# A change to a kernel

A Trainium2 kernel in raw Bass. Each change is traced through the code before it is run; then its result is given, and at the end why.

## The kernel

This version passes the check below. Parts that the changes do not touch are left out, as marked.

~~~python
from contextlib import ExitStack
import concourse.bass as bass
from concourse import mybir
F32 = mybir.dt.float32
BF16 = mybir.dt.bfloat16
I32 = mybir.dt.int32
ALU = mybir.AluOpType
ACT = mybir.ActivationFunctionType
AX_X = mybir.AxisListType.X
P = 128
SLOTS = 6
DEEP = 9
WIDE = 12
BANKS = 3
TILES = 4
GROUP = TILES * P
# ... lines 17 to 20 left out
TAGS = 8
def pipelined(engine, count, stages, slots=SLOTS, start=0, newest_last=False):
# ... lines 23 to 43 left out
def wait(engine, semaphore, value):
    if isinstance(value, int) and value <= 0:
        return
    engine.wait_ge(semaphore, value)
def gnn_kernel(nc, x, src, dst, edge_attr, edge_type, Wq, Wk, Wv, Wek, Wev, Wexp, Wout, bout, W_rel, attn, out):
    N, D = x.shape
    E = src.shape[0]
    H0, HE = Wexp.shape
    R, H1, two_hd = attn.shape
# ... lines 53 to 56 left out
    WINDOWS = -(-N // P)
    LAST = N - (WINDOWS - 1) * P
    COLS = -(-E // (P * TILES)) * TILES
    TAIL = E - (P - 1) * COLS
    IN_GROUPS = COLS // TILES
    FULL = TAIL // TILES
    GROUPS = (E + WINDOWS * (GROUP - 1)) // GROUP
    NPOS = GROUPS * GROUP
    RUN = NPOS // P
    KV = 2 * D
    PAY = D + TAGS
    SROW = HE + TAGS
    FEAT = D + H1
    YROW = FEAT + 4
    ZROW = H1 + 4
# ... lines 72 to 78 stand in the diff
    alphas = nc.dram_tensor("alphas", [NPOS, ZROW], F32).ap()
    names = [0]
    def sb(stack, shape, dtype=F32):
        names[0] += 1
        return stack.enter_context(nc.sbuf_tensor(f"sb{names[0]}", list(shape), dtype))
    def ps(stack, shape, dtype=F32):
        names[0] += 1
        return stack.enter_context(nc.psum_tensor(f"ps{names[0]}", list(shape), dtype))
    spent = []
    def sem(name):
        names[0] += 1
        spent.append(nc.alloc_semaphore(f"{name}_{names[0]}"))
        return spent[-1]
# ... lines 92 to 98 left out
    whole = ExitStack()
    x_sb = sb(whole, [P, WINDOWS, D])
    ident = sb(whole, [P, P])
    ident_bf = sb(whole, [P, P], BF16)
    ones = sb(whole, [P, P])
    before = sb(whole, [P, P])
    after = sb(whole, [P, P])
    count1 = sb(whole, [P, P])
    count8 = sb(whole, [P, P, 2 * TILES], BF16)
    count4 = sb(whole, [P, KEYS2, TILES], BF16)
    count0 = sb(whole, [P, R])
    row1 = sb(whole, [P, R])
    base1 = sb(whole, [P, WINDOWS])
# ... lines 112 to 138 stand in the diff
                for t in (ident, ident_bf):
                    pool.affine_select(out=t[:, :], in_=t[:, :], compare_op=ALU.not_equal, fill=1.0, base=0,
                                       pattern=[[-1, P]], channel_multiplier=1)
                pool.affine_select(out=before[:, :], in_=before[:, :], compare_op=ALU.is_ge, fill=1.0, base=0,
                                   pattern=[[-1, P]], channel_multiplier=1)
                pool.affine_select(out=after[:, :], in_=after[:, :], compare_op=ALU.is_ge, fill=1.0, base=0,
                                   pattern=[[1, P]], channel_multiplier=-1)
                for t, pattern, base, step in ((count1, [[1, P]], 1, 0), (count8, [[1, P], [0, 2 * TILES]], 1, 0),
                                               (count4, [[1, KEYS2], [0, TILES]], 1, 0),
# ... lines 148 to 180 stand in the diff
                    instruction.then_inc(step, 1)
                    dve.wait_ge(step, done[0])
                s, d, t = (i[:, :] for i in ids)
# ... lines 184 to 190 stand in the diff
                then(v.tensor_scalar(part[:, :], s, P - 1, None, ALU.bitwise_and))
                then(v.tensor_scalar(col(LO1), part[:, :], 1.0, None, ALU.add))
                then(v.tensor_scalar(part[:, :], s, 7, None, ALU.arith_shift_right))
                then(v.tensor_scalar(hi1[:, :], part[:, :], 1.0, None, ALU.add))
                v.scalar_tensor_tensor(col(KEY1), col(TYPE), float(P), col(LO1), ALU.mult, ALU.add)
                then(v.tensor_scalar(part[:, :], d, P - 1, None, ALU.bitwise_and))
                then(v.tensor_scalar(col(DLO1), part[:, :], 1.0, None, ALU.add))
                then(v.tensor_scalar(part[:, :], d, 7, None, ALU.arith_shift_right))
                then(v.tensor_scalar(scratch[:, :], part[:, :], float(R), 1.0, ALU.mult, ALU.add))
# ... lines 200 to 202 left out
    def layernorm_relu_input(hn):
        with ExitStack() as st:
# ... lines 205 to 208 left out
            step = sem("step")
# ... lines 210 to 212 left out
            with nc.Block() as block:
                @block.vector
                def _(dve):
                    done = [0]
                    def then(instruction):
                        done[0] += 1
                        instruction.then_inc(step, 1)
                        dve.wait_ge(step, done[0])
# ... lines 221 to 223 left out
                    then(v.tensor_scalar(stat[:, :], stat[:, :], 1.0 / D, None, ALU.mult))
                    then(v.tensor_tensor(hn[:, :, :], x_sb[:, :, :], over, ALU.subtract))
                    then(v.tensor_tensor(square[:, :, :], hn[:, :, :], hn[:, :, :], ALU.mult))
                    v.tensor_reduce(spread[:, :], square[:, :, :], AX_X, ALU.add).then_inc(summed, 1)
                    dve.wait_ge(rooted, 1)
                    then(v.reciprocal(stat[:, :], spread[:, :]))
                    v.tensor_tensor(hn[:, :, :], hn[:, :, :], over, ALU.mult)
                @block.scalar
                def _(act):
# ... lines 233 to 247 stand in the diff
        turned_copied = sem("turned_copied")
# ... lines 249 to 254 stand in the diff
                for n, w in enumerate((Wq, Wk, Wv)):
                    sp.dma_start(w_qkv[:, n, :], w).then_inc(weights, 16)
                def store(i, slot, turn):
                    sp.wait_ge(taken, i + 1)
                    sp.dma_start(kv_table[bass.ds(i * P, P), :], kv[:, slot, :]).then_inc(stored[slot], 16)
# ... lines 260 to 265 stand in the diff
                    wait(act, turned, i - SLOTS + 1)
                    nc.scalar.activation(h[:, slot, :], hn[:, bass.ds(i, 1), :].rearrange("p a d -> p (a d)"),
                                         ACT.Relu).then_inc(relu_done, 1)
                def copy_turned(i, slot, turn):
# ... lines 270 to 343 stand in the diff
                        for j in range(TILES):
                            first = isinstance(i, int) and i == 0 and j == 0
                            final = isinstance(i, int) and i == IN_GROUPS - 1 and j == TILES - 1
# ... lines 347 to 353 stand in the diff
        edges_of = sb(st, [P, WINDOWS])
        whole_groups = sb(st, [P, WINDOWS], I32)
# ... lines 356 to 370 stand in the diff
                pool.iota(group_no[:, :], pattern=[[1, GROUPS]], base=0, channel_multiplier=0,
                          allow_small_or_imprecise_dtypes=True).then_inc(numbered, 1)
            @block.tensor
            def _(pe):
                for n, (count, keys, _, _, _, _) in enumerate(sorts):
                    wait(pe, used, n)
# ... lines 377 to 382 stand in the diff
                def then(instruction):
                    done[0] += 1
                    instruction.then_inc(step, 1)
                    dve.wait_ge(step, done[0])
                v = nc.vector
                dve.wait_ge(numbered, 1)
                v.memset(zero_w[:, :], 0.0)
                for n, (_, keys, per, base, window, clear) in enumerate(sorts):
                    dve.wait_ge(summed, n + 1)
                    then(v.tensor_copy(total[:, 0:keys], ps_total[:, 0:keys]))
                    by_window = total[:, 0:keys].rearrange("p (w k) -> p w k", k=per)
                    then(v.tensor_reduce(edges_of[:, :], by_window, AX_X, ALU.add))
                    then(v.tensor_scalar(whole_groups[:, :], edges_of[:, :], float(GROUP - 1), None, ALU.add))
                    then(v.tensor_scalar(whole_groups[:, :], whole_groups[:, :], GROUP.bit_length() - 1, None,
                                         ALU.arith_shift_right))
                    then(v.tensor_copy(groups_of[:, :], whole_groups[:, :]))
                    then(v.tensor_tensor_scan(groups_upto[:, :], groups_of[:, :], zero_w[:, :], 0.0, ALU.add, ALU.add))
                    offset = column[:, 0:keys].rearrange("p (w k) -> p w k", k=per)
                    then(v.tensor_tensor(offset[:, :, 0], groups_upto[:, :], groups_of[:, :], ALU.subtract))
                    then(v.tensor_scalar(offset[:, :, 0], offset[:, :, 0], float(GROUP), None, ALU.mult))
# ... lines 403 to 417 stand in the diff
        return engine.value_load(window[0:1, bass.ds(i, 1)], min_val=0, max_val=WINDOWS - 1)
    PARTS = 48
    cut = (P - 1) // 16 * 16
    spare = TAIL % TILES
    assert spare > 0
    edges_of_partition = edge_attr[0:(P - 1) * COLS, :].rearrange("(p c) d -> p c d", p=P - 1)
    def load_edges(sp, rows, loaded, scattered):
        def whole_group(i, slot, turn):
            wait(sp, scattered[slot], 64 * turn)
            sp.dma_start(rows[:, slot, :, 0:D],
                         bass.AP(edge_attr.tensor, i * (TILES * D), [[COLS * D, P], [D, TILES], [1, D]])
                         ).then_inc(loaded[slot], PARTS)
        def cut_group(i, slot, turn):
            wait(sp, scattered[slot], 64 * turn)
            here = bass.ds(i * TILES, TILES)
            sp.dma_start(rows[0:cut, slot, :, 0:D], edges_of_partition[0:cut, here, :]).then_inc(loaded[slot], 16)
            sp.dma_start(rows[cut:P - 1, slot, :, 0:D],
                         edges_of_partition[cut:P - 1, here, :]).then_inc(loaded[slot], 16)
            sp.dma_start(rows[P - 1:P, slot, 0:spare, 0:D],
                         edge_attr[E - spare:E, :].unsqueeze(0)).then_inc(loaded[slot], 16)
        pipelined(sp, FULL, [whole_group])
        pipelined(sp, IN_GROUPS, [cut_group], start=FULL)
    def clear_groups(engine, groups, which, part, cleared):
# ... lines 441 to 464 stand in the diff
        at = (j % HALF) * KEYS2 if n else HALF * KEYS2 + (j % HALF) * WINDOWS
        return tables[:, j // HALF, at:at + (KEYS2 if n else WINDOWS)]
    with ExitStack() as st:
        base = sb(st, [P, BANK])
        rows = sb(st, [P, SLOTS, TILES, PAY])
        low = sb(st, [P, SLOTS, 2, TILES], BF16)
        high = sb(st, [P, SLOTS, 2, TILES], BF16)
        hot = sb(st, [P, SLOTS, P, 2 * TILES], BF16)
        hot_hi = [sb(st, [P, SLOTS, n, TILES], BF16) for n in (WINDOWS, KEYS2)]
        hot_t = sb(st, [P, BANKS, 2, TILES, P])
        table = sb(st, [P, BANKS, 2, BANK])
        same = sb(st, [P, 2, TILES, P])
# ... lines 477 to 486 left out
        loaded = [sem(f"loaded{s}") for s in range(SLOTS)]
# ... lines 488 to 490 left out
        hot_ready = sem("hot_ready")
# ... lines 492 to 502 left out
        with nc.Block() as block:
            @block.sync
            def _(sp):
                load_edges(sp, rows, loaded, scattered)
            @block.gpsimd
            def _(pool):
                def scatter(i, slot, turn):
                    pool.wait_ge(index_ready, i + 1)
                    pool.wait_ge(loaded[slot], PARTS * (turn + 1))
# ... lines 512 to 518 left out
                for s in range(SLOTS):
                    pool.wait_ge(scattered[s], 64 * len(range(s, IN_GROUPS, SLOTS)))
            @block.scalar
            def _(act):
                a = nc.scalar
                def tag(i, slot, turn):
# ... lines 525 to 529 left out
                    a.activation(high[:, slot, 0, :], hi1[:, bass.ds(i * TILES, TILES)], ACT.Copy).then_inc(tagged, 1)
                def copies(i, slot, turn):
                    act.wait_ge(hot_turned, i + 1)
                    wait(act, looked_up, i - BANKS + 1)
                    a.activation(hot_t[:, slot % BANKS, :, :, :], ps_hot_t[:, :, :, :], ACT.Copy).then_inc(hot_copied, 1)
                    act.wait_ge(table_grown, i + 1)
                    a.activation(table[:, slot % BANKS, :, :], ps_table[:, :, 0:BANK], ACT.Copy).then_inc(table_copied, 1)
                pipelined(act, IN_GROUPS, [tag, None, copies])
            @block.tensor
            def _(pe):
# ... lines 540 to 545 left out
                def turn_and_grow(i, slot, turn):
                    pe.wait_ge(hot_ready, i + 1)
# ... lines 548 to 586 left out
            def _(dve):
# ... lines 588 to 594 left out
                def one_hots(i, slot, turn):
# ... lines 596 to 599 left out
                    last.then_inc(hot_ready, 1)
                def ranks_of(n, key, i, slot):
                    for j in range(TILES):
                        last = v.scalar_tensor_tensor(same[:, n, j, :], ps_keys[n][:, j, :],
                                                      rows[:, slot, j, D + key:D + key + 1], after[:, :],
                                                      ALU.is_equal, ALU.mult,
                                                      accum_out=rank[:, slot, n, j:j + 1])
# ... lines 607 to 613 left out
                def find(i, slot, turn):
                    dve.wait_ge(looked_up, i + 1)
                    for n, width in enumerate((WINDOWS, KEYS2)):
                        for j in range(TILES):
                            last = v.scalar_tensor_tensor(picked[n][:, j, :], table_part(ps_found, n, j), 1.0,
                                                          hot_hi[n][:, slot, :, j], ALU.mult, ALU.mult,
                                                          accum_out=found[:, slot, n, j:j + 1])
                    last.then_inc(found_read, 1)
                def add_ranks(i, slot, turn):
                    dve.wait_ge(found_read, i + 1)
                    dve.wait_ge(ranked, i + 1)
                    v.tensor_tensor(spot[:, slot, :, :], found[:, slot, :, :], rank[:, slot, :, :],
                                    ALU.add).then_inc(spot_ready, 1)
                def keep_positions(i, slot, turn):
                    dve.wait_ge(spot_ready, i + 1)
                    v.tensor_scalar(rows[:, slot, :, D + SPOT2], spot[:, slot, 1, :], 1.0, None, ALU.add)
                    v.tensor_tensor(index[:, slot, :], spot[:, slot, 0, :], nowhere[:, slot, :],
                                    ALU.add).then_inc(index_ready, 1)
# ... lines 632 to 636 left out
    with ExitStack() as st:
# ... lines 638 to 641 left out
        kv = sb(st, [P, DEEP, TILES, KV])
# ... lines 643 to 654 left out
        weights = sem("weights")
        loaded = [sem(f"loaded{s}") for s in range(DEEP)]
        fetched = [gpsimd_dma_sem(f"fetched{s}") for s in range(DEEP)]
        stored = [sem(f"stored{s}") for s in range(DEEP)]
# ... lines 659 to 674 left out
        with nc.Block() as block:
            @block.sync
            def _(sp):
                sp.dma_start(w_e[:, 0, :], Wek).then_inc(weights, 16)
                sp.dma_start(w_e[:, 1, :], Wev).then_inc(weights, 16)
                for h in range(H0):
                    width = D // H0
                    sp.dma_start(w_exp[h * width:(h + 1) * width, :],
                                 Wexp[h:h + 1, :].to_broadcast([width, HE])).then_inc(weights, 16)
                def load(i, slot, turn):
# ... lines 685 to 687 left out
                    sp.dma_start(rows[:, slot, :, :].rearrange("p j c -> p (j c)"),
                                 by_src_g[bass.ds(i, 1), :, :].rearrange("a p c -> (a p) c")
                                 ).then_inc(loaded[slot], 16)
                pipelined(sp, GROUPS, [load], DEEP)
            @block.gpsimd
            def _(pool):
                def fetch(i, slot, turn):
                    pool.wait_ge(target_ready, i + 1)
                    wait(pool, stored[slot], 32 * turn)
                    wait(pool, product_ready, i - DEEP + 1)
                    pool.sem_inc(begun, 1)
                    for j in range(TILES):
                        pool.indirect_dma_start(
                            kv[:, slot, j, :], None, kv_table[:, :],
                            bass.IndirectOffsetOnAxis(ap=target[:, slot, j:j + 1], axis=0)).then_inc(fetched[slot], 16)
                pipelined(pool, GROUPS, [fetch], DEEP)
            @block.scalar
            def _(act):
                a = nc.scalar
                def early(i, slot, turn):
                    act.wait_ge(loaded[slot], 16 * (turn + 1))
                    wait(act, fetched[slot], 64 * turn)
                    a.activation(target[:, slot, :], rows[:, slot, :, D + DST], ACT.Copy).then_inc(target_ready, 1)
                    wait(act, pick_spread, i - DEEP + 1)
                    a.activation(source[:, slot, :], rows[:, slot, :, D + LO1], ACT.Copy).then_inc(source_ready, 1)
                    wait(act, stored[slot], 32 * turn)
                    a.activation(scored[:, slot, :, HE:SROW], rows[:, slot, :, D:PAY], ACT.Copy).then_inc(tags_copied, 1)
                def copy_edges(i, slot, turn):
                    act.wait_ge(edge_turned, i + 1)
                    wait(act, edge_projected, i - BANKS + 1)
                    a.activation(edge_t[:, slot % BANKS, :], ps_edge_t[:, :], ACT.Copy).then_inc(edge_copied, 1)
                def late(i, slot, turn):
                    act.wait_ge(product_turned, i + 1)
                    wait(act, score_ready, i - BANKS + 1)
                    a.activation(product_t[:, slot % BANKS, :], ps_product_t[:, :], ACT.Copy).then_inc(product_copied, 1)
# ... lines 723 to 726 left out
                def store(i, slot, turn):
                    act.wait_ge(kv_ready, i + 1)
                    act.dma_start(values_g[bass.ds(i, 1), :, :, :].rearrange("a p j c -> (a p) j c"),
                                 kv[:, slot, :, D:KV]).then_inc(stored[slot], 16)
                    act.wait_ge(score_copied, i + 1)
                    act.wait_ge(tags_copied, i + 1)
                    act.dma_start(scores_g[bass.ds(i, 1), :, :].rearrange("a p c -> (a p) c"),
                                 scored[:, slot, :, :].rearrange("p j c -> p (j c)")).then_inc(stored[slot], 16)
                pipelined(act, GROUPS, [early, None, None, copy_edges, None, late, keep_scores, store], DEEP)
                for s in range(DEEP):
                    act.wait_ge(stored[s], 32 * len(range(s, GROUPS, DEEP)))
            @block.vector
            def _(dve):
                v = nc.vector
                def choose(i, slot, turn):
                    dve.wait_ge(pick_spread, i + 1)
                    wait(dve, q_fetched, i - BANKS + 1)
                    v.tensor_scalar(pick[:, slot % BANKS, :], ps_pick[:, :], row1[:, 0:1], None,
                                    ALU.is_equal).then_inc(pick_ready, 1)
                def combine(i, slot, turn):
                    dve.wait_ge(fetched[slot], 64 * (turn + 1))
                    dve.wait_ge(edge_projected, i + 1)
                    v.tensor_tensor(kv[:, slot, :, :], kv[:, slot, :, :], ps_kv[:, :, :], ALU.add).then_inc(kv_ready, 1)
# ... lines 750 to 752 left out
                    v.tensor_tensor(product[:, slot % BANKS, :, :], kv[:, slot, :, 0:D], ps_q[:, :, :],
                                    ALU.mult).then_inc(product_ready, 1)
                pipelined(dve, GROUPS, [choose, combine], DEEP)
            @block.tensor
            def _(pe):
                pe.wait_ge(weights, (2 + H0) * 16)
# ... lines 759 to 769 left out
                def project(i, slot, turn):
# ... lines 771 to 800 left out
    def segment_softmax(table, width, heads, seg, self_minus, beside=None):
        in_runs = table.rearrange("(p t) c -> p t c", p=P)
        flat = table.rearrange("(p t) c -> p (t c)", p=P)
        with ExitStack() as st:
# ... lines 805 to 822 left out
            loaded = sem("loaded")
            stored = sem("stored")
            step = sem("step")
# ... lines 826 to 838 left out
            with nc.Block() as block:
                @block.sync
                def _(sp):
                    sp.dma_start(data[:, :, :].rearrange("p t c -> p (t c)"), flat).then_inc(loaded, 16)
                    sp.wait_ge(filled, 1)
                    sp.dma_start(seg_before[1:P, :], in_runs[0:P - 1, RUN - 1, seg:seg + 1],
                                 allow_slow_non_contiguous=True).then_inc(loaded, 16)
                    sp.dma_start(seg_behind[0:P - 1, :], in_runs[1:P, 0, seg:seg + 1],
                                 allow_slow_non_contiguous=True).then_inc(loaded, 16)
                    sp.wait_ge(weights_ready, heads)
                    sp.dma_start(flat, data[:, :, :].rearrange("p t c -> p (t c)")).then_inc(stored, 16)
                    sp.wait_ge(stored, 16)
# ... lines 851 to 853 left out
                    def then(instruction):
                        done[0] += 1
                        instruction.then_inc(pool_step, 1)
                        pool.wait_ge(pool_step, done[0])
# ... lines 858 to 890 left out
                def _(act):
                    if beside:
                        beside(act)
                    for h in range(heads):
                        act.wait_ge(shifted, h + 1)
                        nc.scalar.activation(data[:, :, h], data[:, :, h], ACT.Exp).then_inc(exponent, 1)
# ... lines 897 to 899 left out
                    def then(instruction):
                        done[0] += 1
                        instruction.then_inc(step, 1)
                        dve.wait_ge(step, done[0])
# ... lines 904 to 967 left out
    def weighted_sums(total, value_groups, weight_groups, width, heads, lo, window):
        with ExitStack() as st:
# ... lines 970 to 973 left out
            loaded = [sem(f"loaded{s}") for s in range(WIDE)]
# ... lines 975 to 979 left out
            cleared = sem("cleared")
            with nc.Block() as block:
                @block.sync
                def _(sp):
                    def load(i, slot, turn):
                        wait(sp, summed, i - WIDE + 1)
                        sp.dma_start(value[:, slot, :, :], value_groups(i)).then_inc(loaded[slot], 16)
                    pipelined(sp, GROUPS, [load], WIDE)
                @block.scalar
                def _(act):
                    def load_weights(i, slot, turn):
                        if slot % 2 == 0:
                            pair = 1 if isinstance(i, int) and i == GROUPS - 1 else 2
                            wait(act, summed, i - WIDE + 2)
                            act.dma_start(weight[:, slot:slot + pair, :],
                                          weight_groups[bass.ds(i, pair), :, :].rearrange("a p c -> p a c")
                                          ).then_inc(weights_loaded[slot // 2], 16)
                    pipelined(act, GROUPS, [load_weights], WIDE)
                @block.gpsimd
                def _(pool):
                    def weigh(i, slot, turn):
                        pool.wait_ge(loaded[slot], 16 * (turn + 1))
                        pool.wait_ge(weights_loaded[slot // 2], 16 * (turn + 1))
                        by_head = value[:, slot, :, :].rearrange("p j (h d) -> p j h d", h=heads)
                        pool.tensor_tensor(by_head, by_head,
                                           weight[:, slot, :].rearrange("p (j c) -> p j c", j=TILES)[:, :, 0:heads].unsqueeze(3)
                                           .to_broadcast([P, TILES, heads, D // heads]), ALU.mult).then_inc(weighted, 1)
                    pipelined(pool, GROUPS, [weigh], WIDE)
                @block.vector
                def _(dve):
# ... lines 1010 to 1020 left out
                    def add(i, slot, turn):
# ... lines 1022 to 1041 left out
        for part in range(2):
# ... lines 1043 to 1048 left out
    with ExitStack() as sums:
# ... lines 1050 to 1053 left out
        with ExitStack() as st:
# ... lines 1055 to 1058 left out
            ps_t = [ps(st, [P, 512]) for _ in range(BANKS)]
            ps_out = [ps(st, [P, 512]) for _ in range(BANKS)]
            weights = sem("weights")
            copied = sem("copied")
            turned = sem("turned")
            turned_copied = sem("turned_copied")
            projected = sem("projected")
            added = sem("added")
            with nc.Block() as block:
                @block.sync
                def _(sp):
                    sp.dma_start(w_out[:, :], Wout).then_inc(weights, 16)
                    sp.dma_start(b_out[:, :], bout.rearrange("(a d) -> a d", a=1)).then_inc(weights, 16)
                @block.scalar
                def _(act):
# ... lines 1074 to 1077 left out
                    def copy_turned(i, slot, turn):
# ... lines 1079 to 1083 left out
                def _(pe):
# ... lines 1085 to 1089 left out
                    def project(i, slot, turn):
                        pe.wait_ge(turned_copied, i + 1)
                        wait(pe, added, i - BANKS + 1)
                        nc.tensor.matmul(ps_out[slot % BANKS][:, 0:D], rows_t[:, slot, :], w_out[:, :], start=True, stop=False)
                        nc.tensor.matmul(ps_out[slot % BANKS][:, 0:D], ones[0:1, :], b_out[:, :], start=False,
                                         stop=True).then_inc(projected, 1)
                    pipelined(pe, WINDOWS, [turn_rows, project])
                @block.vector
                def _(dve):
                    def add(i, slot, turn):
                        dve.wait_ge(projected, i + 1)
                        here = x_sb[:, bass.ds(i, 1), :].rearrange("p a d -> p (a d)")
                        nc.vector.tensor_tensor(here, here, ps_out[slot % BANKS][:, 0:D], ALU.add).then_inc(added, 1)
                    pipelined(dve, WINDOWS, [add])
    with ExitStack() as st:
        hn = sb(st, [P, WINDOWS, D])
# ... lines 1106 to 1109 left out
        h_t = sb(st, [P, SLOTS, P])
        product = sb(st, [P, 2, R * H1, HD1])
        ps_t = [ps(st, [P, 512]) for _ in range(BANKS)]
        ps_feat = [ps(st, [P, R, D]) for _ in range(BANKS)]
        weights = sem("weights")
        relu_done = sem("relu_done")
        turned = sem("turned")
        turned_copied = sem("turned_copied")
        projected = sem("projected")
# ... lines 1119 to 1121 left out
        with nc.Block() as block:
            @block.sync
            def _(sp):
                for r in range(R):
                    sp.dma_start(w_all[:, r, :], W_rel[r, :, :]).then_inc(weights, 16)
                sp.dma_start(attn_all[:, :, :].rearrange("p a b -> p (a b)"),
                             attn.rearrange("(o a) b c -> o (a b c)", o=1).to_broadcast([P, R * H1 * 2 * HD1])
                             ).then_inc(weights, 16)
            @block.scalar
            def _(act):
                def rectify(i, slot, turn):
# ... lines 1133 to 1135 left out
                def copy_turned(i, slot, turn):
# ... lines 1137 to 1145 left out
            def _(pe):
                pe.wait_ge(weights, (R + 1) * 16)
                def turn_h(i, slot, turn):
                    pe.wait_ge(relu_done, i + 1)
                    wait(pe, turned_copied, i - BANKS + 1)
                    nc.tensor.transpose(ps_t[slot % BANKS][:, 0:P], h[:, slot, :], ident[:, :]).then_inc(turned, 1)
                def project(i, slot, turn):
                    pe.wait_ge(turned_copied, i + 1)
                    wait(pe, kept, i - BANKS + 1)
                    wait(pe, scored, i - BANKS + 1)
                    nc.tensor.matmul(ps_feat[slot % BANKS][:, :, :].rearrange("p r d -> p (r d)"), h_t[:, slot, :],
                                     w_all[:, :, :].rearrange("p r d -> p (r d)"), start=True,
                                     stop=True).then_inc(projected, 1)
                pipelined(pe, WINDOWS, [turn_h, project])
# ... lines 1160 to 1177 left out
    with ExitStack() as st:
# ... lines 1179 to 1186 left out
        loaded = [sem(f"loaded{s}") for s in range(SLOTS)]
# ... lines 1188 to 1199 left out
            def _(sp):
                def load(i, slot, turn):
                    wait(sp, tags_kept, i - SLOTS + 1)
                    wait(sp, index_ready, i - SLOTS + 1)
                    wait(sp, sources_spread, i - SLOTS + 1)
                    sp.dma_start(tag_rows[:, slot, :, :].rearrange("p j c -> p (j c)"),
                                 scores_g[bass.ds(i, 1), :, :].rearrange("a p c -> (a p) c")).then_inc(loaded[slot], 16)
                pipelined(sp, GROUPS, [load], SLOTS)
# ... lines 1208 to 1279 left out
    with ExitStack() as st:
# ... lines 1281 to 1288 left out
        both = sb(st, [P, DEEP, TILES, H1])
# ... lines 1290 to 1294 left out
        loaded = [sem(f"loaded{s}") for s in range(DEEP)]
        stored = [sem(f"stored{s}") for s in range(DEEP)]
# ... lines 1297 to 1306 left out
            def _(sp):
                def load(i, slot, turn):
                    wait(sp, result_ready, i - DEEP + 1)
                    wait(sp, tags_kept, i - DEEP + 1)
                    sp.dma_start(rows[:, slot, :, :],
                                 by_dst_rows[bass.ds(i, 1), :, :, D:YROW].rearrange("a p j c -> (a p) j c")
                                 ).then_inc(loaded[slot], 16)
                pipelined(sp, GROUPS, [load], DEEP)
# ... lines 1315 to 1395 left out
    with ExitStack() as st:
# ... lines 1397 to 1401 left out
        stored = sem("stored")
        with nc.Block() as block:
            @block.vector
            def _(dve):
                nc.vector.tensor_tensor(total[:, :, :], total[:, :, :], x_sb[:, :, :], ALU.add).then_inc(added, 1)
            @block.sync
            def _(sp):
                sp.wait_ge(added, 1)
                sp.dma_start(out[0:(WINDOWS - 1) * P, :].rearrange("(w p) d -> p w d", p=P),
                             total[:, 0:WINDOWS - 1, :]).then_inc(stored, 16)
                sp.dma_start(out[(WINDOWS - 1) * P:N, :], total[0:LAST, WINDOWS - 1, :]).then_inc(stored, 16)
                sp.wait_ge(stored, 32)
# ... lines 1414 to 1432 left out
~~~

## The check

Each version is built for the chip and then run in the instruction-level simulator with its race detector on. The run must end, and the outputs must be finite and agree with the reference within bounds. A version can fail by a data race, a semaphore race, a deadlock, NaN or inf, wrong values, a read of memory that it has not written, or a refusal by the build. The simulator fills memory that was never written with NaN and refuses most reads of bytes that still belong to an earlier tile. The race detector takes semaphore waits and drains, with what follows from them, as order. Queue order serves between TensorE's matmuls and transposes, except in the row-tile case below; on another engine it does not order a compute instruction's write after an earlier compute instruction's read, whatever the distance. It also counts as data races, when nothing orders them, two engines on one PSUM bank and 32-partition quadrant, reads included; two matmuls from different row tiles of one tiling mode into one bank and quadrant; and two Pool instructions in which different Q7 cores both read or both write the same 16 partitions, the cores being counted from each operand's start partition. A wait on an engine's compute instruction covers its earlier compute instructions. Most reads of SBUF or PSUM bytes last written under another tensor's name are refused, padding included.

## Change 1, to the kernel above

~~~diff
--- before.py
+++ after.py
@@ -72,7 +72,7 @@
     KEYS2 = WINDOWS * R
     assert HE == 8 and R == 4 and H1 == 4 and D == P and YROW == PAY
     kv_table = nc.dram_tensor("kv_table", [WINDOWS * P, KV], F32).ap()
-    by_src = nc.dram_tensor("by_src", [NPOS + WINDOWS * GROUP, PAY], F32).ap()
+    by_src = nc.dram_tensor("by_src", [NPOS, PAY], F32).ap()
     values = nc.dram_tensor("values", [NPOS, D], F32).ap()
     scores = nc.dram_tensor("scores", [NPOS, SROW], F32).ap()
     by_dst = nc.dram_tensor("by_dst", [NPOS + WINDOWS * GROUP, YROW], F32).ap()
@@ -112,27 +112,60 @@
     base2 = sb(whole, [P, KEYS2])
     window1 = sb(whole, [1, GROUPS], I32)
     window2 = sb(whole, [1, GROUPS], I32)
-    clear1 = sb(whole, [1, 2 * WINDOWS], I32)
     clear2 = sb(whole, [1, 2 * WINDOWS], I32)
     zeros = sb(whole, [P, TILES * PAY])
+    tables0 = ExitStack()
+    q_sb = sb(tables0, [P, WINDOWS, D])
+    edges = ExitStack()
+    tags = sb(edges, [P, COLS, TAGS])
+    hi1 = sb(edges, [P, COLS])
+    by_src_g = by_src.rearrange("(g p j) c -> g p (j c)", p=P, j=TILES)
+    CLEAR = 11
+    assert GROUPS % CLEAR == 0
+    counts = ExitStack()
+    hn = sb(counts, [P, WINDOWS, D])
+    TAIL_PARTS = 14
+    assert TAIL % TAIL_PARTS == 0
+    x_pad = P // 2
+    assert LAST >= x_pad
     with ExitStack() as st:
+        ids = [sb(st, [P, COLS], I32) for _ in range(3)]
+        part = sb(st, [P, COLS], I32)
+        scratch = sb(st, [P, COLS])
         cleared = sem("cleared")
-        loaded = sem("loaded")
+        x_cleared = sem("x_cleared")
+        x_loaded = sem("x_loaded")
+        ids_loaded = sem("ids_loaded")
         made = sem("made")
+        step = sem("step")
         with nc.Block() as block:
-            @block.vector
-            def _(dve):
-                nc.vector.memset(x_sb[:, :, :], 0.0).then_inc(cleared, 1)
-                nc.vector.memset(ones[:, :], 1.0)
             @block.sync
             def _(sp):
-                sp.wait_ge(cleared, 1)
-                sp.dma_start(x_sb[:, 0:WINDOWS - 1, :],
-                             x[0:(WINDOWS - 1) * P, :].rearrange("(w p) d -> p w d", p=P)).then_inc(loaded, 16)
-                sp.dma_start(x_sb[0:LAST, WINDOWS - 1, :], x[(WINDOWS - 1) * P:N, :]).then_inc(loaded, 16)
-                sp.wait_ge(loaded, 32)
+                sp.wait_ge(cleared, 3)
+                for t, given in zip(ids, (src, dst, edge_type)):
+                    sp.dma_start(t[0:P - 1, :],
+                                 given[0:(P - 1) * COLS].rearrange("(p c) -> p c", p=P - 1)).then_inc(ids_loaded, 16)
+            @block.scalar
+            def _(act):
+                act.wait_ge(cleared, 3)
+                for t, given in zip(ids, (src, dst, edge_type)):
+                    act.dma_start(t[P - 1:P, 0:TAIL].rearrange("p (a b) -> p a b", a=TAIL_PARTS),
+                                  given[(P - 1) * COLS:E].rearrange("(p a b) -> p a b", p=1, a=TAIL_PARTS)
+                                  ).then_inc(ids_loaded, 16)
+                act.dma_start(x_sb[:, 0:WINDOWS - 1, :],
+                              x[0:(WINDOWS - 1) * P, :].rearrange("(w p) d -> p w d", p=P)).then_inc(x_loaded, 16)
+                act.wait_ge(x_cleared, 1)
+                act.dma_start(x_sb[0:x_pad, WINDOWS - 1, :],
+                              x[(WINDOWS - 1) * P:(WINDOWS - 1) * P + x_pad, :]).then_inc(x_loaded, 16)
+                act.dma_start(x_sb[x_pad:LAST, WINDOWS - 1, :],
+                              x[(WINDOWS - 1) * P + x_pad:N, :]).then_inc(x_loaded, 16)
+                act.wait_ge(x_loaded, 3 * 16)
             @block.gpsimd
             def _(pool):
+                for t, fill in zip(ids, (-1, -1, -1)):
+                    pool.memset(t[P - 32:P, TAIL:COLS], fill).then_inc(cleared, 1)
+                pool.wait_ge(cleared, 3)
+                pool.memset(zeros[:, :], 0.0)
                 for t in (ident, ident_bf, before, after):
                     pool.memset(t[:, :], 0.0).then_inc(made, 1)
                 pool.wait_ge(made, 4)
@@ -148,33 +181,10 @@
                                                (count0, [[1, R]], 0, 0), (row1, [[P, R]], 1, 1)):
                     pool.iota(t[:, :, :] if t in (count8, count4) else t[:, :], pattern=pattern, base=base, channel_multiplier=step,
                               allow_small_or_imprecise_dtypes=True)
-    tables0 = ExitStack()
-    q_sb = sb(tables0, [P, WINDOWS, D])
-    edges = ExitStack()
-    tags = sb(edges, [P, COLS, TAGS])
-    hi1 = sb(edges, [P, COLS])
-    with ExitStack() as st:
-        ids = [sb(st, [P, COLS], I32) for _ in range(3)]
-        part = sb(st, [P, COLS], I32)
-        scratch = sb(st, [P, COLS])
-        cleared = sem("cleared")
-        loaded = sem("loaded")
-        step = sem("step")
-        with nc.Block() as block:
-            @block.gpsimd
-            def _(pool):
-                for t in ids:
-                    pool.memset(t[:, :], -1).then_inc(cleared, 1)
-            @block.sync
-            def _(sp):
-                sp.wait_ge(cleared, 3)
-                for t, given in zip(ids, (src, dst, edge_type)):
-                    sp.dma_start(t[0:P - 1, :],
-                                 given[0:(P - 1) * COLS].rearrange("(p c) -> p c", p=P - 1)).then_inc(loaded, 16)
-                    sp.dma_start(t[P - 1:P, 0:TAIL],
-                                 given[(P - 1) * COLS:E].rearrange("(p c) -> p c", p=1)).then_inc(loaded, 16)
             @block.vector
             def _(dve):
+                nc.vector.memset(x_sb[x_pad:P, WINDOWS - 1, :], 0.0).then_inc(x_cleared, 1)
+                nc.vector.memset(ones[:, :], 1.0)
                 done = [0]
                 def then(instruction):
                     done[0] += 1
@@ -184,7 +194,7 @@
                 v = nc.vector
                 def col(c):
                     return tags[:, :, c]
-                dve.wait_ge(loaded, 6 * 16)
+                dve.wait_ge(ids_loaded, (3 + 3) * 16)
                 v.tensor_scalar(col(SRC1), s, 1.0, None, ALU.add)
                 v.tensor_copy(col(DST), d)
                 v.tensor_copy(col(TYPE), t)
@@ -233,15 +243,33 @@
                     act.wait_ge(summed, 1)
                     nc.scalar.activation(spread[:, :], spread[:, :], ACT.Sqrt, bias=eps[:, 0:1],
                                          scale=1.0 / D).then_inc(rooted, 1)
+    layernorm_relu_input(hn)
+    def one_hots_of(low, high1, high2, hot, hot_hi):
+        nc.vector.tensor_tensor(hot, low.rearrange("p n j -> p (n j)").unsqueeze(1).to_broadcast([P, P, 2 * TILES]),
+                                count8[:, :, :], ALU.is_equal)
+        nc.vector.tensor_tensor(hot_hi[0], high1.unsqueeze(1).to_broadcast([P, WINDOWS, TILES]),
+                                count4[:, 0:WINDOWS, :], ALU.is_equal)
+        return nc.vector.tensor_tensor(hot_hi[1], high2.unsqueeze(1).to_broadcast([P, KEYS2, TILES]),
+                                       count4[:, :, :], ALU.is_equal)
+    count_src = sb(counts, [P, WINDOWS])
+    count_dst = sb(counts, [P, KEYS2])
+    EVERY = IN_GROUPS // WINDOWS
     with ExitStack() as st:
-        hn = sb(st, [P, WINDOWS, D])
-        layernorm_relu_input(hn)
+        COUNT_SLOTS = EVERY
+        hot = sb(st, [P, COUNT_SLOTS, P, 2 * TILES], BF16)
+        hot_hi = [sb(st, [P, COUNT_SLOTS, n, TILES], BF16) for n in (WINDOWS, KEYS2)]
+        low = sb(st, [P, COUNT_SLOTS, 2, TILES], BF16)
+        high = sb(st, [P, COUNT_SLOTS, 2, TILES], BF16)
         w_qkv = sb(st, [P, 3, D])
         h = sb(st, [P, SLOTS, D])
         h_t = sb(st, [P, SLOTS, P])
         kv = sb(st, [P, SLOTS, KV])
         ps_t = [ps(st, [P, 512]) for _ in range(BANKS)]
         ps_qkv = [ps(st, [P, 512]) for _ in range(BANKS)]
+        ps_count = [ps(st, [P, n]) for n in (WINDOWS, KEYS2)]
+        copied = sem("copied")
+        hot_ready = sem("hot_ready")
+        counted = sem("counted")
         weights = sem("weights")
         relu_done = sem("relu_done")
         turned = sem("turned")
@@ -249,6 +277,7 @@
         projected = sem("projected")
         taken = sem("taken")
         stored = [sem(f"stored{s}") for s in range(SLOTS)]
+        emptied = sem("emptied")
         with nc.Block() as block:
             @block.sync
             def _(sp):
@@ -260,6 +289,13 @@
                 pipelined(sp, WINDOWS, [store])
                 for s in range(SLOTS):
                     sp.wait_ge(stored[s], 16 * len(range(s, WINDOWS, SLOTS)))
+            @block.gpsimd
+            def _(pool):
+                by_clear = by_src.rearrange("(n g p j) c -> n p g (j c)", g=CLEAR, p=P, j=TILES)
+                with pool.Fori(0, GROUPS // CLEAR) as k:
+                    pool.dma_start(by_clear[bass.ds(k, 1), :, :, :].rearrange("a p g c -> (a p) g c"),
+                                   zeros[:, :].unsqueeze(1).to_broadcast([P, CLEAR, TILES * PAY])).then_inc(emptied, 16)
+                pool.wait_ge(emptied, GROUPS // CLEAR * 16)
             @block.scalar
             def _(act):
                 def rectify(i, slot, turn):
@@ -270,74 +306,39 @@
                     act.wait_ge(turned, i + 1)
                     wait(act, projected, i - SLOTS + 1)
                     nc.scalar.activation(h_t[:, slot, :], ps_t[slot % BANKS][:, 0:P], ACT.Copy).then_inc(turned_copied, 1)
-                pipelined(act, WINDOWS, [rectify, copy_turned])
-            @block.tensor
-            def _(pe):
-                pe.wait_ge(weights, 3 * 16)
-                def turn_h(i, slot, turn):
-                    pe.wait_ge(relu_done, i + 1)
-                    wait(pe, turned_copied, i - BANKS + 1)
-                    nc.tensor.transpose(ps_t[slot % BANKS][:, 0:P], h[:, slot, :], ident[:, :]).then_inc(turned, 1)
-                def project(i, slot, turn):
-                    pe.wait_ge(turned_copied, i + 1)
-                    wait(pe, taken, i - BANKS + 1)
-                    nc.tensor.matmul(ps_qkv[slot % BANKS][:, 0:3 * D], h_t[:, slot, :],
-                                     w_qkv[:, :, :].rearrange("p a d -> p (a d)"), start=True,
-                                     stop=True).then_inc(projected, 1)
-                pipelined(pe, WINDOWS, [turn_h, project])
-            @block.vector
-            def _(dve):
                 def take(i, slot, turn):
-                    dve.wait_ge(projected, i + 1)
-                    wait(dve, stored[slot], 16 * turn)
-                    nc.vector.tensor_copy(q_sb[:, bass.ds(i, 1), :].rearrange("p a d -> p (a d)"),
-                                          ps_qkv[slot % BANKS][:, 0:D])
-                    nc.vector.tensor_copy(kv[:, slot, :], ps_qkv[slot % BANKS][:, D:3 * D]).then_inc(taken, 1)
-                pipelined(dve, WINDOWS, [take])
-    def one_hots_of(low, high1, high2, hot, hot_hi):
-        nc.vector.tensor_tensor(hot, low.rearrange("p n j -> p (n j)").unsqueeze(1).to_broadcast([P, P, 2 * TILES]),
-                                count8[:, :, :], ALU.is_equal)
-        nc.vector.tensor_tensor(hot_hi[0], high1.unsqueeze(1).to_broadcast([P, WINDOWS, TILES]),
-                                count4[:, 0:WINDOWS, :], ALU.is_equal)
-        return nc.vector.tensor_tensor(hot_hi[1], high2.unsqueeze(1).to_broadcast([P, KEYS2, TILES]),
-                                       count4[:, :, :], ALU.is_equal)
-    counts = ExitStack()
-    count_src = sb(counts, [P, WINDOWS])
-    count_dst = sb(counts, [P, KEYS2])
-    with ExitStack() as st:
-        hot = sb(st, [P, SLOTS, P, 2 * TILES], BF16)
-        hot_hi = [sb(st, [P, SLOTS, n, TILES], BF16) for n in (WINDOWS, KEYS2)]
-        low = sb(st, [P, SLOTS, 2, TILES], BF16)
-        high = sb(st, [P, SLOTS, 2, TILES], BF16)
-        ps_count = [ps(st, [P, n]) for n in (WINDOWS, KEYS2)]
-        copied = sem("copied")
-        hot_ready = sem("hot_ready")
-        counted = sem("counted")
-        with nc.Block() as block:
-            @block.scalar
-            def _(act):
+                    act.wait_ge(projected, i + 1)
+                    wait(act, stored[slot], 16 * turn)
+                    nc.scalar.activation(q_sb[:, bass.ds(i, 1), :].rearrange("p a d -> p (a d)"),
+                                         ps_qkv[slot % BANKS][:, 0:D], ACT.Copy)
+                    nc.scalar.activation(kv[:, slot, :], ps_qkv[slot % BANKS][:, D:3 * D], ACT.Copy).then_inc(taken, 1)
                 def copy_keys(i, slot, turn):
                     here = bass.ds(i * TILES, TILES)
-                    wait(act, hot_ready, i - SLOTS + 1)
+                    wait(act, hot_ready, i - COUNT_SLOTS + 1)
                     nc.scalar.activation(low[:, slot, 0, :], tags[:, here, LO1], ACT.Copy)
                     nc.scalar.activation(low[:, slot, 1, :], tags[:, here, DLO1], ACT.Copy)
                     nc.scalar.activation(high[:, slot, 0, :], hi1[:, here], ACT.Copy)
                     nc.scalar.activation(high[:, slot, 1, :], tags[:, here, HI2], ACT.Copy).then_inc(copied, 1)
-                pipelined(act, IN_GROUPS, [copy_keys])
+                def copy_some_keys(i, slot, turn):
+                    for u in range(EVERY):
+                        copy_keys(i * EVERY + u, u % COUNT_SLOTS, i)
+                pipelined(act, WINDOWS, [copy_some_keys, rectify, copy_turned, take])
+                pipelined(act, IN_GROUPS, [copy_keys], slots=COUNT_SLOTS, start=WINDOWS * EVERY)
             @block.vector
             def _(dve):
                 def one_hots(i, slot, turn):
                     dve.wait_ge(copied, i + 1)
-                    wait(dve, counted, i - SLOTS + 1)
+                    wait(dve, counted, i - COUNT_SLOTS + 1)
                     last = one_hots_of(low[:, slot, :, :], high[:, slot, 0, :], high[:, slot, 1, :],
                                        hot[:, slot, :, :], [hot_hi[n][:, slot, :, :] for n in range(2)])
                     last.then_inc(hot_ready, 1)
-                pipelined(dve, IN_GROUPS, [one_hots])
+                pipelined(dve, IN_GROUPS, [one_hots], COUNT_SLOTS)
                 dve.wait_ge(counted, IN_GROUPS)
                 nc.vector.tensor_copy(count_src[:, :], ps_count[0][:, :])
                 nc.vector.tensor_copy(count_dst[:, :], ps_count[1][:, :])
             @block.tensor
             def _(pe):
+                pe.wait_ge(weights, 3 * 16)
                 def count(i, slot, turn):
                     pe.wait_ge(hot_ready, i + 1)
                     for n in range(2):
@@ -347,7 +348,21 @@
                             last = nc.tensor.matmul(ps_count[n][:, :], hot[:, slot, :, n * TILES + j],
                                                     hot_hi[n][:, slot, :, j], start=first, stop=final)
                     last.then_inc(counted, 1)
-                pipelined(pe, IN_GROUPS, [count])
+                def turn_h(i, slot, turn):
+                    pe.wait_ge(relu_done, i + 1)
+                    wait(pe, turned_copied, i - BANKS + 1)
+                    nc.tensor.transpose(ps_t[slot % BANKS][:, 0:P], h[:, slot, :], ident[:, :]).then_inc(turned, 1)
+                def count_some(i, slot, turn):
+                    for u in range(EVERY):
+                        count(i * EVERY + u, u, i)
+                def project(i, slot, turn):
+                    pe.wait_ge(turned_copied, i + 1)
+                    wait(pe, taken, i - BANKS + 1)
+                    nc.tensor.matmul(ps_qkv[slot % BANKS][:, 0:3 * D], h_t[:, slot, :],
+                                     w_qkv[:, :, :].rearrange("p a d -> p (a d)"), start=True,
+                                     stop=True).then_inc(projected, 1)
+                pipelined(pe, WINDOWS, [count_some, turn_h, project])
+                pipelined(pe, IN_GROUPS, [count], COUNT_SLOTS, start=WINDOWS * EVERY)
     with ExitStack() as st:
         total = sb(st, [P, KEYS2])
         column = sb(st, [P, KEYS2])
@@ -356,15 +371,19 @@
         groups_of = sb(st, [P, WINDOWS])
         groups_upto = sb(st, [P, WINDOWS])
         zero_w = sb(st, [P, WINDOWS])
-        group_no = sb(st, [1, GROUPS])
-        window_f = [sb(st, [1, GROUPS]) for _ in range(2)]
+        group_no = sb(st, [P, GROUPS])
+        behind = sb(st, [P, GROUPS])
+        own_upto = sb(st, [P, 1])
+        ps_window = ps(st, [1, GROUPS])
+        mapped = sem("mapped")
+        counted_up = sem("counted_up")
         ps_total = ps(st, [P, 512])
         ps_before = ps(st, [P, 512])
         numbered = sem("numbered")
         summed = sem("summed")
         used = sem("used")
         step = sem("step")
-        sorts = ((count_src, WINDOWS, 1, base1, window1, clear1), (count_dst, KEYS2, R, base2, window2, clear2))
+        sorts = ((count_src, WINDOWS, 1, base1, window1, None), (count_dst, KEYS2, R, base2, window2, clear2))
         with nc.Block() as block:
             @block.gpsimd
             def _(pool):
@@ -377,6 +396,9 @@
                     nc.tensor.matmul(ps_total[:, 0:keys], ones[:, :], count[:, :], start=True, stop=True)
                     nc.tensor.matmul(ps_before[:, 0:keys], before[:, :], count[:, :], start=True,
                                      stop=True).then_inc(summed, 1)
+                    pe.wait_ge(mapped, n + 1)
+                    nc.tensor.matmul(ps_window[:, :], ones[0:WINDOWS - 1, 0:1], behind[0:WINDOWS - 1, :], start=True,
+                                     stop=True).then_inc(counted_up, 1)
             @block.vector
             def _(dve):
                 done = [0]
@@ -403,15 +425,16 @@
                     for k in range(1, per):
                         then(v.tensor_tensor(offset[:, :, k], offset[:, :, k - 1], by_window[:, :, k - 1], ALU.add))
                     then(v.tensor_tensor(base[:, :], column[:, 0:keys], ps_before[:, 0:keys], ALU.add))
-                    v.tensor_scalar(clear[:, 0:WINDOWS], groups_upto[0:1, :], 1.0, 0.0, ALU.subtract, ALU.max)
-                    v.tensor_scalar(clear[:, WINDOWS:2 * WINDOWS], group_no[:, 0:WINDOWS],
-                                    groups_upto[0:1, WINDOWS - 1:WINDOWS], None, ALU.add)
-                    then(v.memset(window_f[0][:, :], 0.0))
-                    for w in range(WINDOWS - 1):
-                        then(v.scalar_tensor_tensor(window_f[(w + 1) % 2][:, :], group_no[:, :],
-                                                    groups_upto[0:1, w:w + 1], window_f[w % 2][:, :],
-                                                    ALU.is_ge, ALU.add))
-                    v.tensor_copy(window[:, :], window_f[(WINDOWS - 1) % 2][:, :]).then_inc(used, 1)
+                    if clear is not None:
+                        v.tensor_scalar(clear[:, 0:WINDOWS], groups_upto[0:1, :], 1.0, 0.0, ALU.subtract, ALU.max)
+                        v.tensor_scalar(clear[:, WINDOWS:2 * WINDOWS], group_no[0:1, 0:WINDOWS],
+                                        groups_upto[0:1, WINDOWS - 1:WINDOWS], None, ALU.add)
+                    then(v.scalar_tensor_tensor(zero_w[:, :], groups_upto[:, :], 1.0, ident[:, 0:WINDOWS], ALU.mult,
+                                                ALU.mult, accum_out=own_upto[:, 0:1]))
+                    v.tensor_scalar(behind[:, :], group_no[:, :], own_upto[:, 0:1], None, ALU.is_ge).then_inc(mapped, 1)
+                    dve.wait_ge(counted_up, n + 1)
+                    then(v.tensor_copy(window[:, :], ps_window[:, :]))
+                    v.memset(zero_w[:, :], 0.0).then_inc(used, 1)
                     dve.wait_ge(used, n + 1)
     counts.close()
     def window_of(engine, window, i):
@@ -441,24 +464,7 @@
         with engine.Fori(part * WINDOWS, (part + 1) * WINDOWS) as i:
             g = engine.value_load(which[0:1, bass.ds(i, 1)], min_val=0, max_val=GROUPS + WINDOWS - 1)
             engine.dma_start(groups[bass.ds(g, 1), :, :].rearrange("a p c -> (a p) c"), zeros[:, :]).then_inc(cleared, 16)
-    by_src_g = by_src.rearrange("(g p j) c -> g p (j c)", p=P, j=TILES)
     by_dst_g = by_dst.rearrange("(g p j) c -> g p (j c)", p=P, j=TILES)
-    zeroed = sem("zeroed")
-    cleared_src = [sem(f"cleared_src{part}") for part in range(2)]
-    with nc.Block() as block:
-        @block.gpsimd
-        def _(pool):
-            pool.memset(zeros[:, :], 0.0).then_inc(zeroed, 1)
-        @block.sync
-        def _(sp):
-            sp.wait_ge(zeroed, 1)
-            clear_groups(sp, by_src_g, clear1, 0, cleared_src[0])
-            sp.wait_ge(cleared_src[0], WINDOWS * 16)
-        @block.scalar
-        def _(act):
-            act.wait_ge(zeroed, 1)
-            clear_groups(act, by_src_g, clear1, 1, cleared_src[1])
-            act.wait_ge(cleared_src[1], WINDOWS * 16)
     HALF = TILES // 2
     BANK = HALF * (KEYS2 + WINDOWS)
     def table_part(tables, n, j):
~~~

### Trace

1. Hunks in order.
- `by_src` shrinks to `[NPOS, PAY]`.
- `clear1` goes. `hn` moves into `counts`. The x load, id load and constant building share one block (`cleared`, `x_cleared`, `x_loaded`, `ids_loaded`, `made`, `step`).
- The DVE wait becomes `ids_loaded` at 96.
- The Q/K/V block merges with the counting block. Its buffers `hot`, `hot_hi`, `low`, `high` get `COUNT_SLOTS = EVERY` slots, `take` moves to ScalarE, and Pool zeroes all of `by_src` (`emptied`).
- The sort phase replaces its `window_f` chain with `own_upto`, `behind` and a matmul into `ps_window` (`mapped`, `counted_up`).
- The old `clear1` block and `zeroed` go.

2. Id buffers. Pool fills `t[P - 32:P, TAIL:COLS]`, which is partitions 96..127, and three increments bring `cleared` to 3. SP and ACT both wait for 3. SP then writes partitions 0..126 in all columns, and ACT writes partition 127 in columns 0..TAIL. Is any byte unwritten? Only partition 127 from TAIL to COLS lacks a DMA, and the memset holds it at -1. The two queues write disjoint partitions. DVE waits for (3+3)*16 = 96, which is the full sum of six DMAs, so no partial count can pass it.

3. Pool cores. The id memsets start at partition 96 and the `zeros` memset at 0, so different cores write partitions 96..127. `pool.wait_ge(cleared, 3)` stands between them. The three id memsets share a start, and all later Pool operands start at 0.

4. x load. DVE clears `x_sb[64:128, WINDOWS - 1]`. ACT loads windows 0..WINDOWS-2 with no wait, touching other columns. It then waits for `x_cleared` before rows 0..63 and 64..LAST-1. Rows LAST..127 keep the zero. ACT waits for 48, three full DMAs. Start 64 with 64 partitions and start 96 with 32 are quadrant-aligned. `ones`, `zeros` and the constants are first used in later blocks. The earlier form of the block likewise left `ones` without a semaphore, so order rests on the end of `nc.Block()`, as for every table handed between phases.

5. Stack order. `counts` opens after `edges`, and `hn` is its first member. `st` closes before `layernorm_relu_input(hn)`, and only then are `count_src` and `count_dst` added. `counts.close()` follows the sort. `hn` is fully written by the layernorm before `rectify` reads it. N and E are not printed, so the space total cannot be formed.

6. Counting slots. Group i*EVERY+u takes slot u, matching DVE's `pipelined(dve, IN_GROUPS, [one_hots], COUNT_SLOTS)`. The tail starts at WINDOWS*EVERY, a multiple of EVERY, so at slot 0. First trip: `wait(act, hot_ready, u - EVERY + 1)` is at most 0 and is skipped. At i=1, u=0 it waits for 1, the one-hot of group 0, which read slot 0. At the last tail group IN_GROUPS-1 it waits for IN_GROUPS-EVERY, again the previous owner. DVE rewrites `hot` only after `counted` reaches i-EVERY+1. PE reads after `hot_ready` i+1. These distances agree.

7. Accumulation. `first` needs an integer i of 0. Count is stage 0 of three on PE, so its trip 0 lies in the fill of the pipeline; the body of `pipelined` is left out. Can the interleaved transposes and projections clear the bits of `ps_count`? `start=True` clears one bank, and three `ps_t` and three `ps_qkv` tensors of 512 fp32 fill six banks. The two `ps_count` tensors must already sit in separate banks: by the Trainium skill's PSUM page a second `first_mm` in one bank would have erased the first group's bits, and the earlier counting passes. The total is eight banks, which fits.

8. Deadlock. In round r ACT runs keys(r), rectify(r-1), copy_turned(r-2), take(r-3). PE runs count(r), turn(r-1), project(r-2). keys(r) needs one-hots through window r-1, whose slots need counts only through window r-2. copy_turned(r-2) needs turn(r-2) from PE round r-1. take(r-3) needs project(r-3), also PE round r-1. PE round r-1 needs keys(r-1), rectify(r-2) and copy_turned(r-3), all in ACT round r-1, and `taken` for window r-6. ACT round r thus depends on PE round r-1, and that on ACT round r-1: no cycle, whatever the stage order. In the drain ACT finishes its takes before the tail keys, and PE finishes its projections before the tail counts.

9. Moved `take`. It waits for `projected` i+1 and `stored[slot]` 16*turn, copies q and then kv, and increments `taken` on the second. SP stores after `taken`. PE reuses a bank after `taken` i-2. DVE touches PSUM only in `ps_count`, after `counted` reaches IN_GROUPS. ScalarE may read PSUM and write SBUF in fp32.

10. Zeroing `by_src`. GROUPS/11 DMAs each write 11 whole groups from `zeros` broadcast over 11, so every row is named once and GROUPS % 11 is asserted 0. A piece is 4*136*4 = 2176 B; 128*11 = 1408 pieces, 88 per engine, is small. The wait takes the complete sum. Scatters come in a later block. Does a scatter need the removed rows? The old extra rows served `clear1`, whose values reach past GROUPS. Real edges fill positions below NPOS. What `nowhere` and the scatter bound do with padding is in lines left out.

11. `emptied` comes from `sem`, while `fetched` comes from `gpsimd_dma_sem`, whose body is left out. The Trainium skill asks for a dedicated semaphore that is 0 at first DMA use and waits in multiples of 16; the printed use meets this. Whether the helper guards something more stays open.

12. Window map. `groups_upto` is equal on all partitions, because `ps_total` comes from `ones`. Multiplying by `ident[:, 0:WINDOWS]` and summing gives `own_upto[p] = groups_upto[p]`. `behind` is group_no >= that value. The matmul over partitions 0..WINDOWS-2 yields the same count as the old WINDOWS-1 steps. `group_no` and `ident` cover all partitions. `zero_w` is used as scratch output: does sort 1 scan garbage? `v.memset(zero_w[:, :], 0.0).then_inc(used, 1)` restores it, and DVE waits for `used`.

13. Sort semaphores. PE waits for `mapped` 1, increments `counted_up` to 1, then waits for `used` 1 before the next matmuls. DVE reads `ps_window` after `counted_up` n+1 and rewrites `behind` only later. Sort 1 repeats with 2. `ps_window`, `ps_total` and `ps_before` need three banks if GROUPS is at most 512, which is not printed.

14. Removed block. Its readers of `zeros` are gone, and `zeros` is written earlier. `clear1` is skipped by `if clear is not None`; `clear2` is still built from `group_no[0:1, 0:WINDOWS]`.

15. No printed line yields a fault. The riskiest new access is the reuse of `hot` across interleaved counting, closed by `wait(dve, counted, i - COUNT_SLOTS + 1)`. What remains is unseen: SBUF space, the Pool DMA semaphore and the scatter bound. The forecast is a pass.

Verdict before the run: it passes the check (chance of passing: 77 in 100).

### Result

The version passed the check. It also gave the right result on a Trainium2 chip.

## Why change 1 passed

A near version failed with a data race:

~~~text
RaceCondition: Serialization hazard (Pool instruction with Q7 core 0 writing SBUF partitions 96-111 then Pool instruction with Q7 core 6 writing SBUF partitions 96-111): the earlier instruction is Pool instruction #7 and engine Pool is only synchronized with Pool instructions through #4 when the current instruction issues; two Q7 cores both reading, or both writing, the same 16 SBUF partitions at the same time can corrupt data and hang the Pool engine (seen on trn2 hardware). Make the Pool engine wait for the earlier instruction's completion before it issues the current one.
Earlier instruction:
[cut]
~~~

From that version to this one:

~~~diff
--- before.py
+++ after.py
@@ -165,4 +165,5 @@
                 for t, fill in zip(ids, (-1, -1, -1)):
                     pool.memset(t[P - 32:P, TAIL:COLS], fill).then_inc(cleared, 1)
+                pool.wait_ge(cleared, 3)
                 pool.memset(zeros[:, :], 0.0)
                 for t in (ident, ident_bf, before, after):
~~~

The riskiest place is Pool's own queue at the top of the merged block. Each id buffer is now filled by `pool.memset(t[P - 32:P, TAIL:COLS], fill)`, whose operand starts at partition 96, and next comes `pool.memset(zeros[:, :], 0.0)`, which starts at 0. Q7 cores are counted from the start partition. Core 0 therefore writes partitions 96 to 111 in the first form, and core 6 writes them in the second. Different bytes do not help, because the checker's rule counts two cores both writing the same 16 partitions. The Trainium skill's GPSIMD page adds that consecutive Pool instructions are no barrier between cores.

`pool.wait_ge(cleared, 3)` closes this: all three id memsets have completed before `zeros` is written.

The near version lacks exactly that line. Its message names core 0, then core 6, on partitions 96-111. The pair is likely an id memset, as Pool instruction #7, and the `zeros` memset; the message as printed names neither tensor. The waits on `cleared` in SP and ACT did not hold Pool back. `pool.wait_ge(made, 4)` stands after the `zeros` and constant memsets, too late for this pair.

The message calls the hazard real on trn2 hardware. This version, with the wait, also ran correctly on the chip.

The trace in hindsight. The forecast was right. Step 3 decided it: it named the differing start partitions and quoted the wait that the near version lacks.

Step 4 is false in "ACT loads windows 0..WINDOWS-2 with no wait": `act.wait_ge(cleared, 3)` comes first, and only `x_cleared` is not awaited. Step 12's "own_upto[p] = groups_upto[p]" holds for p below WINDOWS; higher partitions get 0, and the matmul does not read them. Step 3's "all later Pool operands start at 0" reaches past what is printed, since Pool code of later blocks is left out.

Step 7 inferred separate banks for the `ps_count` tensors and relied on the unseen body of `pipelined`. The pass settles the doubts of steps 5, 10, 11 and 13 for the checked input: space, scatter bound, the `emptied` semaphore and PSUM room.

To carry over. When a Pool memset is narrowed to start at a partition other than 0, work out which Q7 core writes each 16 partitions there and in the neighbouring Pool instructions, and look for a Pool wait on the earlier one's completion wherever the cores differ.
